# A change to a kernel

A Trainium2 kernel in raw Bass. Each change is traced through the code before it is run; then its result is given, and at the end why.

## The inputs

From the reference program:

~~~python
kernel_name = 'mk_seq_preln_d1_jaxref_r8_92be91'
_drawn_inputs = setup_inputs
def setup_inputs(seed: int=0):
    np.random.seed(seed)
    _w = jnp.asarray
    def _L0_attn_setup():
        import jax, jax.numpy as jnp
        import numpy as np
        B, L, D = (2, 256, 256)
        H, HK = (32, 8)
        HD = D // H
        W = 128
        key = jax.random.key(seed)
        ks = jax.random.split(key, 5)
        s = 1.0 / np.sqrt(D).astype(np.float32)
        return {'x': jax.random.normal(ks[0], (B, L, D), jnp.float32), 'wq': jax.random.normal(ks[1], (D, D), jnp.float32) * s, 'wk': jax.random.normal(ks[2], (D, HK * HD), jnp.float32) * s, 'wv': jax.random.normal(ks[3], (D, HK * HD), jnp.float32) * s, 'wo': jax.random.normal(ks[4], (D, D), jnp.float32) * s}
    _L0_attn_in = _L0_attn_setup()
    def _L0_ffn_setup():
        import jax, jax.numpy as jnp
        import numpy as np
        E, TOPK, H, I, NSH = (8, 2, 256, 640, 2)
        B, S = (2, 128)
        key = jax.random.key(seed)
        ks = jax.random.split(key, 8)
        sc = 0.02
        return {'x': jax.random.normal(ks[0], (B, S, H), dtype=jnp.float32), 'w_router': jax.random.normal(ks[1], (E, H), dtype=jnp.float32), 'wg': jax.random.normal(ks[2], (E, I, H), dtype=jnp.float32) * sc, 'wu': jax.random.normal(ks[3], (E, I, H), dtype=jnp.float32) * sc, 'wd': jax.random.normal(ks[4], (E, H, I), dtype=jnp.float32) * sc, 'sg': jax.random.normal(ks[5], (NSH, I, H), dtype=jnp.float32) * sc, 'su': jax.random.normal(ks[6], (NSH, I, H), dtype=jnp.float32) * sc, 'sd': jax.random.normal(ks[7], (NSH, H, I), dtype=jnp.float32) * sc}
    _L0_ffn_in = _L0_ffn_setup()
    _d = {'L0_attn_x': _L0_attn_in['x'], 'L0_attn_wq': _L0_attn_in['wq'], 'L0_attn_wk': _L0_attn_in['wk'], 'L0_attn_wv': _L0_attn_in['wv'], 'L0_attn_wo': _L0_attn_in['wo'], 'L0_ffn_w_router': _L0_ffn_in['w_router'], 'L0_ffn_wg': _L0_ffn_in['wg'], 'L0_ffn_wu': _L0_ffn_in['wu'], 'L0_ffn_wd': _L0_ffn_in['wd'], 'L0_ffn_sg': _L0_ffn_in['sg'], 'L0_ffn_su': _L0_ffn_in['su'], 'L0_ffn_sd': _L0_ffn_in['sd']}
    _x0 = _d['L0_attn_x']
    _d['L0_attn_x'] = jax.random.normal(jax.random.fold_in(jax.random.key(seed), 1), (2, 1024, 256), dtype=_x0.dtype)
    del _x0
    return _d
def setup_inputs(seed=0):
    import zlib
    import numpy as np
    out = dict(_drawn_inputs(seed))
    spreads = {}
    factors = {'L0_ffn_w_router': 3.41, 'L0_ffn_wg': 2.991, 'L0_ffn_wu': 2.963, 'L0_ffn_wd': 2.961}
    for name, (base, spread) in spreads.items():
        noise = np.random.default_rng([zlib.crc32(name.encode()), seed]).standard_normal(out[name].shape)
        drawn = base * np.exp(spread * noise) if base else spread * noise
        out[name] = jnp.asarray(drawn.astype(out[name].dtype))
    for name, factor in factors.items():
        out[name] = (out[name] * factor).astype(out[name].dtype)
    return out
~~~

## The kernel

This version passes the check below. Parts that the changes do not touch are left out, as marked.

~~~python
from contextlib import ExitStack
import numpy as np
import concourse.bass as bass
from concourse import mybir
P = 128
B, L, D = 2, 1024, 256
T = B * L
NT = T // P
H, KV, HD = 32, 8, 8
REP = H // KV
BAND = 128
E, TOPK, I, NSH = 8, 2, 640, 2
KD = D // P
KI = I // P
NC = 4
CT = T // NC
TPC = CT // P
NG = B * KV
# ... lines 19 to 21 left out
SCALE = 1.0 / float(np.sqrt(np.float32(HD)))
BOUNDED = 40.0
ROUNDING = 1.02
PARTS = 3
ROWS = PARTS * PARTS * HD
SHIFT_ROWS = 2
# ... lines 28 to 34 stand in the diff
BLOCKS, BW = KD + 1, 2 * I
assert KI * D == BW
WSLOTS = 4
PRODUCTS = ((0, 0), (0, 1), (1, 0))
# ... lines 39 to 41 left out
F32 = mybir.dt.float32
F32R = mybir.dt.float32r
BF16 = mybir.dt.bfloat16
I32 = mybir.dt.int32
# ... lines 46 to 77 stand in the diff
    shift_scr = nc.dram_tensor("shift_scr", [NG, SHIFT_ROWS, REP * KT, P], BF16).ap()
    w_scr = nc.dram_tensor("w_scr", [E * BLOCKS, P, 2, BW], F32).ap()
    o_scr = nc.dram_tensor("o_scr", [QC, NG, REP, 2 * HD, CT], F32).ap()
    xn_scr = nc.dram_tensor("xn_scr", [T + P, D], F32).ap()
    ctx = ExitStack()
    with ctx:
        def sb(name, shape, dt=F32):
            return ctx.enter_context(nc.sbuf_tensor(name, shape, dt))[tuple(slice(None) for _ in shape)]
        def sem(name):
            return ctx.enter_context(nc.semaphore(name))
        xres = sb("xres", [P, NT, D])
# ... lines 89 to 107 left out
        tile_ef = sb("tile_ef", [P, NTILE])
        tile_slot = sb("tile_slot", [P, NTILE], I32)
        tile_need = sb("tile_need", [P, NTILE], I32)
        tile_after = sb("tile_after", [P, NTILE], I32)
        tile_first = sb("tile_first", [P, NTILE])
        adds_before = sb("adds_before", [P, NTILE])
        last_pairs = sb("last_pairs", [P, 1], I32)
        tile_end = sb("tile_end", [P, E], I32)
        steps = sb("steps", [P, NTILE])
        tile_starts = sb("tile_starts", [P, NTILE + 1])
        prio = sb("prio", [P, NT, E])
# ... lines 119 to 124 stand in the diff
        fence = sb("fence", [P, 2 * WSLOT + ARENA])
        start = nc.sbuf_base - 4 * (2 * WSLOT + ARENA)
        def at(name, shape, dt, word):
            return nc.alloc_sbuf_tensor_at(name, shape, dt, offset=start + 4 * word)[tuple(slice(None) for _ in shape)]
        wr_all = at("wr_all", [P, WSLOTS, BLOCKS, 2, BW], F32R, 0)
        arena = at("arena", [P, ARENA], F32, 2 * WSLOT)
        X2, HSH = 2 * WSLOT, 2 * WSLOT + 2 * KD * T
        HR = 3
        x2T = at("x2T", [P, 2, KD, T], F32R, 2 * WSLOT + X2)
        hsh = at("hsh", [P, HR, 2, CT], F32R, 2 * WSLOT + HSH)
        w_staged = wr_all[:, 1, 1:3]
        parts = at("parts", [P, 2, 3, PARTS, CT], BF16, 0)
        top = [0]
        def carve(n):
            a = arena[:, top[0]:top[0] + n]
# ... lines 140 to 146 stand in the diff
        x1T = carve(2 * KD * CT).rearrange("p (s k t) -> p s k t", s=2, k=KD)
        rem = carve(2 * 3 * CT).rearrange("p (s m t) -> p s m t", s=2, m=3)
        assert top[0] <= ring_end
        top[0] = 0
        gqst = carve(REP * L // 2).bitcast(BF16).rearrange("p (h q) -> p h q", h=REP)
        gkst = carve(L // 2).bitcast(BF16)
        top[0] = WSLOT
        xnc = carve(TPC * D).rearrange("p (t d) -> p t d", d=D)
# ... lines 155 to 179 left out
        raw = at("raw", [P, 2, BW], F32, 2 * WSLOT + top[0])
# ... lines 181 to 184 left out
        vst = carve(2 * KT * 32).rearrange("p (s t c) -> p s t c", s=2, t=KT)
        qst = carve(2 * REP // 2 * L // 2).bitcast(BF16).rearrange("p (s h q) -> p s h q", s=2, h=REP // 2)
        kst = carve(2 * L // 2).bitcast(BF16).rearrange("p (s k) -> p s k", s=2)
# ... lines 188 to 200 left out
        osb = carve(QC * 512).rearrange("p (s q) -> p s q", s=QC)
# ... lines 202 to 209 left out
        ps = ctx.enter_context(nc.psum_tensor("ps", [P, 8, 512], F32))[:, :, :]
        w_in, const = sem("w_in"), sem("const")
        dve_step, pool_step = sem("dve_step"), sem("pool_step")
        a_xn, a_tp, a_xT, a_proj, a_v, a_vsb = (sem(n) for n in ("a_xn", "a_tp", "a_xT", "a_proj", "a_v", "a_vsb"))
        a_p0, a_rem, a_p1, a_p2 = (sem(n) for n in ("a_p0", "a_rem", "a_p1", "a_p2"))
        qk_stored = [sem("qk_stored0"), sem("qk_stored1")]
        shift_stored = sem("shift_stored")
        m_in, m_scores, m_free, m_t, m_shift = (sem(n) for n in ("m_in", "m_scores", "m_free", "m_t", "m_shift"))
# ... lines 218 to 224 stand in the diff
        r_exp, r_sel, r_rank, r_hot, r_table, r_tiles, r_index = (sem(n) for n in (
            "r_exp", "r_sel", "r_rank", "r_hot", "r_table", "r_tiles", "r_index"))
        w_raw, w_stored = [sem("w_raw0"), sem("w_raw1")], [sem("w_stored0"), sem("w_stored1")]
        w_hi, w_split, w_ready = sem("w_hi"), sem("w_split"), sem("w_ready")
        w_loaded = [sem(f"w_loaded{n}") for n in range(WSLOTS)]
        c_xlo, s_hi, s_split, e_xlo, e_hThi, r_pos, r_pos_hot, r_place = (sem(n) for n in (
            "c_xlo", "s_hi", "s_split", "e_xlo", "e_hThi", "r_pos", "r_pos_hot", "r_place"))
        s_gu, s_act, s_hid, s_down, s_out = (sem(n) for n in ("s_gu", "s_act", "s_hid", "s_down", "s_out"))
        e_in = [sem("e_in0"), sem("e_in1")]
        e_tx, e_xT, e_gu, e_act, e_hid, e_th, e_hT, e_mm, e_y = (sem(n) for n in (
            "e_tx", "e_xT", "e_gu", "e_act", "e_hid", "e_th", "e_hT", "e_mm", "e_y"))
        row_out = [sem(f"row_out{c}") for c in range(NC)]
        e_added = [sem("e_added0"), sem("e_added1")]
        y_free, now_ix = sem("y_free"), sem("now_ix")
        apart = sem("apart")
        ln_var, ln_sd = sem("ln_var"), sem("ln_sd")
        first_const, zero_ready, ident_ready = sem("first_const"), sem("zero_ready"), sem("ident_ready")
        x_in = [sem(f"x_in{c}") for c in range(NC)]
        a_sq, a_norm, u_norm, u_top, u_root, u_row, u_bias, u_flag = (sem(n) for n in (
            "a_sq", "a_norm", "u_norm", "u_top", "u_root", "u_row", "u_bias", "u_flag"))
        u_shift, u_step, a_normax = sem("u_shift"), sem("u_step"), sem("a_normax")
        band_ready = sem("band_ready")
# ... lines 247 to 249 left out
        A_DVE = A_LN
        C_DVE = 4 + TPC + 2 * TPC + 1 + TPC - 1
        QK_STORE = 16 * 3
        STACK_IN = 16 * 2 * PARTS
        PAIR_IN = 2 * (STACK_IN + 16)
        block = ctx.enter_context(nc.Block())
        def wait_apart(eng, what, value):
            eng.wait_ge(what, value)
            eng.sem_inc(apart, 1)
        def layernorm(eng, src, dst, base, n0, xn_done, round_):
            n = n0
            for t in range(TPC):
                nc.vector.bn_stats(stats[:, t, :], src(t)).then_inc(dve_step, 1)
                n += 1
            for t in range(TPC):
                wait_apart(eng, dve_step, base + n0 + t + 1)
                nc.vector.bn_aggr(meanvar[:, t, :], stats[:, t, :]).then_inc(dve_step, 1)
                n += 1
            eng.wait_ge(dve_step, base + n)
# ... lines 269 to 272 left out
            eng.wait_ge(dve_step, base + n)
# ... lines 274 to 291 left out
        def _(sp):
            for one in (*qk_stored, m_scores, shift_stored, *o_stored, c_proj, c_kept, m_shift, s_hid, s_out, e_xT,
                        e_hid, e_hT, e_y, e_xlo, e_mm, *w_stored, a_vsb, a_normax, c_lsb):
                sp.sem_inc(one, FIRST)
            sp.sem_inc(w_split, 2)
# ... lines 297 to 312 left out
            def load_stack(n, s):
                for half in range(2):
                    x0, r0 = half * (REP // 2 * L), half * HALF
                    for r, m in enumerate(PARTNERS):
                        sp.dma_start(qst[r0:r0 + m * HD, s, :, :],
                                     q_scr[0:m, ds(n, 1), :, x0:x0 + REP // 2 * L].rearrange("a o d x -> (o d) a x")) \
                            .then_inc(st_in[s], 16)
                        sp.dma_start(kst[r0:r0 + m * HD, s, :],
                                     k_scr[r, ds(n * HD, HD), :].unsqueeze(1).to_broadcast([HD, m, L])) \
                            .then_inc(st_in[s], 16)
                        r0 += m * HD
            for c in range(NC):
                b, qc = divmod(c, QC)
                for m in range(3):
                    sp.wait_ge(a_p2, c * 3 + m + 1)
                    r0, r = (b * (H * HD) + m * P, P) if m < 2 else (b * (KV * HD), KV * HD)
                    rows = (q_rows if m < 2 else k_scr)[:, r0:r0 + r, qc * CT:(qc + 1) * CT]
                    sp.dma_start(rows.rearrange("a r t -> r a t"), parts[0:r, qc, m, :, :]).then_inc(qk_stored[qc], 16)
# ... lines 331 to 337 left out
            def load_shift(n, s):
                for half in range(2):
                    r0, n0 = half * HALF + PAIR_ROWS, half * (REP // 2 * KT)
                    sp.dma_start(qst[r0:r0 + SHIFT_ROWS, s, :, :],
                                 shift_scr[ds(n, 1), :, n0:n0 + REP // 2 * KT, :]
                                 .rearrange("o a (h t) q -> (o a) h (t q)", h=REP // 2)).then_inc(st_in[s], 16)
            sp.wait_ge(u_flag, 1)
            with sp.If(sp.value_load(flag[0:1, 0:1], min_val=0, max_val=1) > 0):
                for qc in range(QC):
                    sp.wait_ge(qk_stored[qc], B * QK_STORE + FIRST)
                with sp.Fori(0, NG) as n:
                    sp.wait_ge(m_scores, n * (REP * KT) + FIRST)
# ... lines 350 to 353 left out
                sp.wait_ge(shift_stored, 32 + 16 * NG + FIRST)
                sp.wait_ge(m_scores, NG * REP * KT + FIRST)
# ... lines 356 to 367 left out
            def store_acc(n, qc):
                sp.wait_ge(acc_free, n * QC + (2 + qc + 1))
                for h in range(REP):
                    sp.dma_start(o_scr[qc, ds(n, 1), h, :, :].rearrange("o r t -> (o r) t"),
                                 osb[32 * h:32 * h + 2 * HD, qc, :]).then_inc(o_stored[qc], 16)
            def load_raw(n, blocks, first):
                for p in range(2):
                    sp.wait_ge(w_split, n * 2 + (p + 1))
                    sp.dma_start(raw[:, p, :], blocks[ds(n * 2 + (p - first), 1)].rearrange("o p n -> (o p) n")) \
                        .then_inc(w_raw[p], 16)
            def store_split(n):
                for p in range(2):
                    sp.wait_ge(w_split, n * 2 + (p + 3))
# ... lines 381 to 406 stand in the diff
                    for part, dst in ((0, numer), (1, denom)):
                        n0 = b * KV + k * (KV // 2)
                        sp.dma_start(dst[:, k, :], o_scr[qc, n0:n0 + KV // 2, :, part * HD:(part + 1) * HD, :]
# ... lines 410 to 416 stand in the diff
                sp.wait_ge(c_proj, c * 2 + FIRST)
                load_sums(c)
            sp.wait_ge(p_free, (NG + 1) * UNITS)
            for qc in range(QC):
                sp.wait_ge(o_stored[qc], 16 * REP * NG + FIRST)
            for p in range(2):
                sp.wait_ge(w_stored[p], 16 * SPLIT_PAIRS + FIRST)
            def load_expert(e):
                n = slot_of(e)
                for k in range(BLOCKS):
                    sp.dma_start(wr_all[:, n, k].rearrange("p w n -> p (w n)").bitcast(F32),
                                 w_scr[e * BLOCKS + k].rearrange("p w n -> p (w n)")).then_inc(w_loaded[n], 16)
                    sp.wait_ge(w_loaded[n], 16 * (e // WSLOTS * BLOCKS + k + 1))
                sp.sem_inc(w_ready, 1)
            load_expert(0)
            def store_rows(c):
                sp.wait_ge(s_out, c * TPC + TPC + FIRST)
                sp.dma_start(out[c * CT:(c + 1) * CT, :].rearrange("(t p) d -> p t d", p=P),
                             xres[:, c * TPC:(c + 1) * TPC, :]).then_inc(row_out[c], 16)
# ... lines 436 to 455 left out
        def _(pool):
            n = [0]
            def step(ins):
                n[0] += 1
                ins.then_inc(pool_step, 1)
                pool.wait_ge(pool_step, n[0])
            step(nc.gpsimd.memset(ident[:, :], 0.0))
            nc.gpsimd.affine_select(out=ident[:, :], in_=ident[:, :], compare_op=ALU.not_equal, fill=1.0, base=0,
                                    pattern=[[-1, P]], channel_multiplier=1).then_inc(ident_ready, 1)
# ... lines 465 to 469 left out
            for w, rows in enumerate((REP * HD, HD)):
                step(nc.gpsimd.affine_select(out=headsum[:, w, :], in_=headsum[:, w, :], compare_op=ALU.is_ge, fill=0.0,
                                             base=0, pattern=[[-rows, 32]], channel_multiplier=1))
                nc.gpsimd.affine_select(out=headsum[:, w, :], in_=headsum[:, w, :], compare_op=ALU.is_ge, fill=0.0,
                                        base=rows - 1, pattern=[[rows, 32]], channel_multiplier=-1) \
# ... lines 475 to 477 left out
            nc.gpsimd.memset(qst[:, :, :, :].bitcast(F32), 0.0).then_inc(const, 1)
            nc.gpsimd.memset(kst[:, :, :], 1.0).then_inc(const, 1)
            nc.gpsimd.memset(ones_row[:, :], 1.0).then_inc(const, 1)
            step(nc.gpsimd.memset(before[:, :], 1.0))
            nc.gpsimd.affine_select(out=before[:, :], in_=before[:, :], compare_op=ALU.is_gt, fill=0.0, base=0,
                                    pattern=[[1, P]], channel_multiplier=-1).then_inc(const, 1)
# ... lines 484 to 487 left out
            nc.gpsimd.iota(adds_before[:, :].rearrange("p (i a) -> p i a", a=2), [[16, NTILE // 2], [16, 2]], base=0,
                           channel_multiplier=0, allow_small_or_imprecise_dtypes=True).then_inc(const, 1)
# ... lines 490 to 495 left out
            nc.gpsimd.iota(tile_starts[:, :], [[P, NTILE + 1]], base=0, channel_multiplier=0,
# ... lines 497 to 499 left out
            nc.gpsimd.iota(prio[:, :, :], [[0, NT], [-1, E]], base=E, channel_multiplier=0,
                           allow_small_or_imprecise_dtypes=True).then_inc(const, 1)
            wide = (2 * KT - 1) * P
            step(nc.gpsimd.memset(bandmask[:, :], MASKED))
            step(nc.gpsimd.affine_select(out=bandmask[:, :], in_=bandmask[:, :], compare_op=ALU.is_gt, fill=0.0,
                                         base=(KT - 1) * P, pattern=[[-1, wide]], channel_multiplier=1))
# ... lines 506 to 521 stand in the diff
            def gather(j, p, n):
                need = pool.value_load(tile_need[0:1, ds(j, 1)], min_val=1, max_val=E)
                wait_apart(pool, w_ready, need)
                stage(now_from[:, p:p + 1], slot_from[:, ds(j, 1)], n)
# ... lines 526 to 528 left out
            def add(j, i, p, n):
                pool.wait_ge(e_y, j + 1 + FIRST)
                stage(now_to[:, p:p + 1], slot_to[:, ds(j, 1)], n)
                after = pool.value_load(tile_after[0:1, ds(j, 1)], min_val=16, max_val=16 * (NTILE // 2 + 1))
                wait_apart(pool, e_added[1 - p], after)
# ... lines 534 to 538 left out
                pool.sem_inc(y_free, 1)
# ... lines 540 to 554 left out
                    gather(j + 4, p, i * 4 + (p * 2 + 5))
                    add(j, i, p, i * 4 + (p * 2 + 6))
            pairs = for_pairs(pool, 2, pair_rows)
            for j in range(4):
# ... lines 559 to 565 stand in the diff
            def xT1_out(c):
                act.wait_ge(a_tp, c + 1)
                for k in range(KD):
                    nc.scalar.copy(x1T[:, c % 2, k, :], ps[:, k, :]).then_inc(a_xT, 1)
            def first_parts(c):
                qc = c % QC
                act.wait_ge(qk_stored[qc], c // QC * QK_STORE + FIRST)
                for m in range(3):
                    r = P if m < 2 else KV * HD
                    act.wait_ge(a_proj, c * 3 + m + 1)
                    nc.scalar.copy(parts[0:r, qc, m, 0, :], ps[0:r, 2 + m, :]).then_inc(a_p0, 1)
                    act.wait_ge(a_p0, c * 3 + m + 1)
                    nc.scalar.activation(squares[0:r, qc, m, :], parts[0:r, qc, m, 0, :], ACT.Square).then_inc(a_sq, 1)
                    act.wait_ge(a_rem, c * 3 + m + 1)
                    nc.scalar.copy(parts[0:r, qc, m, 1, :], rem[0:r, qc, m, :]).then_inc(a_p1, 1)
            for dst, w in ((wq_sb, wq), (wk_sb, wk), (wv_sb, wv), (wo_sb, wo), (wr_sb, wr)):
                act.dma_start(dst, w.rearrange("(k p) n -> p k n", p=P)).then_inc(w_in, 16)
# ... lines 583 to 588 left out
                    xT1_out(c + 1)
                if c + 2 < NC:
                    root(c + 3)
            act.wait_ge(u_top, 1)
# ... lines 593 to 605 stand in the diff
                    nc.scalar.copy(x2T[:, 0, k, ds(c * CT, CT)], ps[:, 6 + k, :]).then_inc(c_xT, 1)
                act.dma_start(xn_scr[ds(c * CT, CT), :].rearrange("(t p) d -> p t d", p=P), xnc).then_inc(c_kept, 16)
            STEPS = NSH * KI
            def shared(c, more):
# ... lines 610 to 624 left out
            nc.scalar.activation(rt[:, 0, :, :], logits[:, :, :], ACT.Exp, scale=-1.0).then_inc(r_exp, 1)
# ... lines 626 to 640 left out
            def pair(i):
                for p in range(2):
                    j = i * 2 + p
                    hT_out(j, p)
                    gate(j + 1, 1 - p)
                    xT_out(j + 2, p)
# ... lines 647 to 652 left out
        def _(dve):
            dve.sem_inc(m_free, 2)
            dve.sem_inc(a_p1, 3)
            dve.sem_inc(acc_free, 2)
            dve.sem_inc(y_free, 1)
# ... lines 658 to 661 left out
            def last_parts(c):
                b, qc = divmod(c, QC)
                for m in range(3):
                    r = P if m < 2 else KV * HD
                    dve.wait_ge(a_p0, c * 3 + m + 1)
                    nc.vector.tensor_tensor(rem[0:r, qc, m, :], ps[0:r, 2 + m, :], parts[0:r, qc, m, 0, :],
                                            ALU.subtract).then_inc(a_rem, 1)
                    dve.wait_ge(a_p1, c * 3 + (m + 1 + 3))
                    nc.vector.tensor_tensor(parts[0:r, qc, m, 2, :], rem[0:r, qc, m, :], parts[0:r, qc, m, 1, :],
                                            ALU.subtract).then_inc(a_p2, 1)
# ... lines 672 to 704 left out
            nc.vector.tensor_copy(shift_fill, ps[:, 7, 128:129].to_broadcast([P, 512])).then_inc(u_bias, 1)
            base = NC * A_DVE
            dve.wait_ge(u_flag, 2)
            with dve.If(dve.value_load(flag[0:1, 0:1], min_val=0, max_val=1) > 0):
                dve.wait_ge(band_ready, 1)
                with dve.Fori(0, NG) as g:
                    for q in range(REP * KT):
                        wait_apart(dve, m_scores, g * (REP * KT) + (q + 1) + FIRST)
                        w0 = (KT - 1 - q % KT) * P
                        nc.vector.tensor_tensor_reduce(
                            out=maxjunk[:, q % 2, :], in0=ps[:, 2 * (q % 2):2 * (q % 2) + 2, :].rearrange("p b n -> p (b n)"),
                            in1=bandmask[:, w0:w0 + L], scale=1.0, scalar=-3.0e38, op0=ALU.add, op1=ALU.max,
# ... lines 717 to 719 left out
                    nc.vector.tensor_scalar(shift[0:REP * KT, 0, :], ps[0:REP * KT, 7, 0:P], -1.0, None, ALU.mult) \
                        .then_inc(m_step, 1)
                    dve.wait_ge(m_step, g + 1)
                    nc.vector.scalar_tensor_tensor(out=shift[0:REP * KT, 1, :], in0=ps[0:REP * KT, 7, 0:P], scalar=-1.0,
                                                   in1=shift[0:REP * KT, 0, :], op0=ALU.mult, op1=ALU.subtract) \
                        .then_inc(m_shift, 1)
# ... lines 726 to 759 stand in the diff
            INVERT = 4
            def invert(c, i):
                if i == 0:
                    dve.wait_ge(c_in, c * 64 + 64)
                n = CT // INVERT
                nc.vector.reciprocal(denom[:, :, i * n:(i + 1) * n], denom[:, :, i * n:(i + 1) * n]).then_inc(dve_step, 1)
            def normalize(c):
                dve.wait_ge(dve_step, c * C_DVE + (first_base + INVERT))
# ... lines 768 to 780 left out
            def xT_copy(c):
# ... lines 782 to 785 left out
                nc.vector.tensor_tensor(x2T[:, 1, :, ds(c * CT, CT)], xTc, x2T[:, 0, :, ds(c * CT, CT)].bitcast(F32),
                                        ALU.subtract).then_inc(c_xlo, 1)
# ... lines 788 to 793 left out
            def shared(c, more, routing=()):
                if more:
                    invert(c + 1, 0)
                for q in range(STEPS):
# ... lines 798 to 801 left out
                    nc.vector.tensor_tensor(hsh[:, q % HR, 1, :], hsf[:, q % 2, :], hsh[:, q % HR, 0, :].bitcast(F32),
                                            ALU.subtract).then_inc(s_split, 1)
# ... lines 804 to 807 left out
                    if more and q == 4:
                        new_rows(c + 1)
                    if more and q == 7:
                        xT_copy(c + 1)
                    if more and q == 9:
                        logits_out(c + 1)
                    if not more and q < len(routing):
                        routing[q]()
                dve.wait_ge(s_down, c + 1)
# ... lines 817 to 826 stand in the diff
            with dve.Fori(0, NC - 1) as c:
                shared(c, True)
            base += NC * C_DVE
            count = [base]
# ... lines 831 to 834 left out
            score, eq, first, second, s2, sel, pre = (rt[:, i] for i in range(1, 8))
# ... lines 836 to 873 left out
            def count_tiles():
# ... lines 875 to 880 left out
                pair = [end0, end1]
# ... lines 882 to 889 left out
            def place():
# ... lines 891 to 961 left out
            def xT_low(j, p):
                dve.wait_ge(e_xT, j + 1 + FIRST)
                nc.vector.tensor_tensor(xsT[:, p, 1], ps[:, 7, 0:D].rearrange("p (k t) -> p k t", k=KD),
                                        xsT[:, p, 0].bitcast(F32), ALU.subtract).then_inc(e_xlo, 1)
# ... lines 966 to 992 left out
        def _(pe):
# ... lines 994 to 1036 left out
            with pe.If(pe.value_load(flag[0:1, 0:1], min_val=0, max_val=1) > 0):
                with pe.Fori(0, NG) as n:
                    pe.wait_ge(m_in, n * STACK_IN + STACK_IN)
                    for h in range(REP):
                        for qt in range(KT):
                            q = h * KT + qt
                            pe.wait_ge(m_free, n * (REP * KT) + (q + 1))
                            for half in range(2):
                                last = nc.tensor.matmul(ps[:, 2 * (q % 2) + half, :], gqst[0:ROWS, h, qt * P:(qt + 1) * P],
                                                        gkst[0:ROWS, half * 512:(half + 1) * 512], start=True, stop=True)
                            last.then_inc(m_scores, 1)
                    pe.wait_ge(m_free, n * (REP * KT) + (REP * KT + 2))
# ... lines 1049 to 1098 stand in the diff
                pe.wait_ge(c_lsb, c + FIRST)
                for t in range(TPC):
                    for k in range(KD):
                        last = nc.tensor.matmul(ps[:, 6 + t // 2, t % 2 * D:(t % 2 + 1) * D],
# ... lines 1103 to 1120 left out
            def ranks():
# ... lines 1122 to 1124 left out
                nc.tensor.matmul(ps[:, 7, 0:NT * E], onesb[:, :], sel, start=True, stop=True).then_inc(r_rank, 1)
# ... lines 1126 to 1146 left out
            def shared_down(c, q):
                if q == 0:
                    pe.wait_ge(s_out, c * TPC + FIRST)
# ... lines 1150 to 1159 left out
            def shared(c, more):
# ... lines 1161 to 1180 left out
            pe.wait_ge(w_split, (E + NSH) * BLOCKS + 2)
# ... lines 1182 to 1185 left out
            def routed_xT(j, p, half):
                pe.wait_ge(e_in[p], half * 16 + 16)
# ... lines 1188 to 1240 left out
            def pair_of_tiles(i):
# ... lines 1242 to 1246 left out
                _, slot_3 = routed_rest(j + 1, 1, lambda: slot_2, i + 1, lambda: slot_tile(j + 3))
                routed_down(j + 1, 1, slot_1)
                routed_up_first(j + 3, 1, slot_3)
            pe.wait_ge(s_out, NC * TPC + FIRST)
# ... lines 1251 to 1256 left out
def kernel(**inputs):
# ... lines 1258 to 1277 left out
    args = [nc.dram_tensor(k, v.shape, mybir.dt.from_np(v.dtype), kind="ExternalInput").ap() for k, v in arrays.items()]
    args.append(nc.dram_tensor("out", (T + P, D), F32, kind="ExternalOutput").ap())
# ... lines 1280 to 1282 left out
~~~

## The check

Each version is built for the chip and then run in the instruction-level simulator with its race detector on. The run must end, and the outputs must be finite and agree with the reference within bounds. A version can fail by a data race, a semaphore race, a deadlock, NaN or inf, wrong values, a read of memory that it has not written, or a refusal by the build. The simulator fills memory that was never written with NaN and refuses most reads of bytes that still belong to an earlier tile.

## Change 1, to the kernel above

~~~diff
--- before.py
+++ after.py
@@ -28,7 +28,6 @@
 PARTNERS = (3, 2, 2)
 PAIR_ROWS = HD * sum(PARTNERS)
 HALF = P // 2
-HEAD_ORDER = (0, 2, 1, 3)
 assert PAIR_ROWS + SHIFT_ROWS <= HALF
 NTILE = TOPK * T // P + E
 NSLOT = NTILE * P
@@ -46,32 +45,73 @@
 U32 = mybir.dt.uint32
 ds = bass.ds
 QC, KT = L // 512, L // P
-UNITS = QC * KT
-CHUNKS = UNITS * REP
-GROUP = 3
-GROUPS = [(c, min(GROUP, CHUNKS - c)) for c in range(0, CHUNKS, GROUP)]
-NGR = len(GROUPS)
 FIRST = 1
-RING = 24
+QP, QW = L // (2 * P), 2 * P
+RING = 12
+BUFS = 3
 LAG = 3
 def slot_of(e):
     return (e + 2) % WSLOTS
-def unit_of(c):
-    return c // REP
-def last_group(u):
-    return (u * REP + REP - 1) // GROUP
-def masked_tiles(u):
-    qc, kt = divmod(u, KT)
-    return [(qt - qc * TPC, qt == kt) for qt in (kt, kt + 1) if qc * TPC <= qt < (qc + 1) * TPC]
-MASK_OPS = sum(len(masked_tiles(u)) for u in range(UNITS))
-def masks_until(u):
-    return sum(len(masked_tiles(v)) for v in range(u + 1))
-def freed_by(k):
-    c, m = GROUPS[k]
-    back = [(0, unit_of(a - RING)) if a >= RING else (1, unit_of(a + (CHUNKS - 1 - a) // RING * RING))
-            for a in range(c, c + m)]
-    same = [u for b, u in back if b == 0]
-    return (0, max(same)) if same else (1, max(u for _, u in back))
+def tiles_of(a):
+    masked = [2 * a] + ([2 * a - 1] if a else []) + [2 * a + 1]
+    return masked + [kt for kt in range(KT) if kt not in masked]
+UNIT = [(a, kt) for a in range(QP) for kt in tiles_of(a)]
+UNITS = len(UNIT)
+def source_of(a):
+    return a * KT
+def below_of(a):
+    return a * KT + 1
+def own_of(a):
+    return a * KT + (2 if a else 1)
+SOURCES = [source_of(a) for a in range(1, QP)]
+EXP_NO = {k: i for i, k in enumerate(k for k in range(UNITS) if k not in SOURCES)}
+NEXP = len(EXP_NO)
+MERGE_NO = {own_of(0): 0}
+for _a in range(1, QP):
+    MERGE_NO[below_of(_a)], MERGE_NO[own_of(_a)] = 2 * _a - 1, 2 * _a
+NMERGE = len(MERGE_NO)
+def buffers():
+    buf, turn = [], [0, 1, 2]
+    for k in range(UNITS):
+        if k % KT == 3 and k // KT in (1, 3):
+            i, j = (k - 3) % BUFS, (k - 2) % BUFS
+            turn[i], turn[j] = turn[j], turn[i]
+        buf.append(turn[k % BUFS])
+    return buf
+BUF = buffers()
+SLOT = [k % RING for k in range(UNITS)]
+def tenant_before(k, place):
+    for v in range(k - 1, -1, -1):
+        if place[v] == place[k]:
+            return 0, v
+    for v in range(UNITS - 1, -1, -1):
+        if place[v] == place[k]:
+            return 1, v
+def value_order():
+    order, at = [], [[] for _ in range(UNITS)]
+    for a in range(QP):
+        x = a * KT
+        ready = (x + 2, x + 3) if a == 0 else (x + 1, x + 3)
+        later = (x + 1, x + 4) if a == 0 else (x + 2, x + 4)
+        for j, units in ((x + 3, ready), (x + 6, (x,)), (x + 7, later), (x + 9, (x + 5, x + 6)), (x + 11, (x + 7,))):
+            order += units
+            back, j = divmod(j, UNITS)
+            for u in units:
+                if j == 3 and back:
+                    at[j].insert(0, (back, u))
+                else:
+                    at[j].append((back, u))
+    for j in range(UNITS):
+        at[j].sort(key=lambda v: (-v[0], order.index(v[1])))
+    return {k: i for i, k in enumerate(order)}, at
+VALUE_NO, VALUES_AT = value_order()
+MASK_OPS = 3 + 4 * (QP - 1)
+def masks_before(k):
+    a, kt = UNIT[k]
+    m = 3 + 4 * (a - 1)
+    if a == 0:
+        return {0: 2, 1: 3}.get(kt)
+    return {below_of(a): m + 2, source_of(a): m + 3, own_of(a): m + 4}.get(k)
 def build(nc, x, wq, wk, wv, wo, wr, wexp, wsh, out):
     q_scr = nc.dram_tensor("q_scr", [PARTS, NG, HD, REP * L], BF16).ap()
     k_scr = nc.dram_tensor("k_scr", [PARTS, NG * HD, L], BF16).ap()
@@ -119,6 +159,8 @@
         selb = sb("selb", [P, NT, E], BF16)
         before = sb("before", [P, P], BF16)
         onesb = sb("onesb", [P, P], BF16)
+        keep_own = sb("keep_own", [P, P])
+        keep_below = sb("keep_below", [P, P])
         WEXP = BLOCKS * BW
         WSLOT = 2 * WEXP
         ARENA = 29952
@@ -140,7 +182,7 @@
             top[0] += n
             assert top[0] <= ARENA, top[0]
             return a
-        prob = carve(RING * 512).rearrange("p (c q) -> p c q", c=RING)
+        prob = carve(RING * REP * QW).rearrange("p (c h q) -> p c h q", c=RING, h=REP)
         ring_end = top[0]
         top[0] = 0
         xn1 = carve(2 * TPC * D).rearrange("p (s t d) -> p s t d", s=2, d=D)
@@ -218,7 +260,7 @@
         m_step = sem("m_step")
         st_in = [sem("st_in0"), sem("st_in1")]
         s_ready, s_free, masked, p_free, acc_free = (sem(n) for n in ("s_ready", "s_free", "masked", "p_free", "acc_free"))
-        v_staged = sem("v_staged")
+        v_staged, merged, keep_ready = sem("v_staged"), sem("merged"), sem("keep_ready")
         o_stored = [sem("o_stored0"), sem("o_stored1")]
         c_in, c_oT, c_proj, c_xn, c_kept, c_tp = (sem(n) for n in ("c_in", "c_oT", "c_proj", "c_xn", "c_kept", "c_tp"))
         c_xT, c_xTc, c_lg, c_lsb = (sem(n) for n in ("c_xT", "c_xTc", "c_lg", "c_lsb"))
@@ -381,26 +423,31 @@
                     sp.dma_start(w_scr[ds(n * 2 + p, 1)].rearrange("o p w n -> (o p) (w n)"),
                                  w_staged[:, p].rearrange("p w n -> p (w n)").bitcast(F32)).then_inc(w_stored[p], 16)
             SPLIT_PAIRS = E * BLOCKS // 2
-            def pair_io(n, s, split, more):
-                if split == "experts":
+            def load_next(n):
+                if isinstance(n, int) and n >= SPLIT_PAIRS:
+                    load_raw(n, wsh, E * BLOCKS)
+                else:
                     load_raw(n, wexp, 0)
-                elif split == "shared":
-                    load_raw(n, wsh, E * BLOCKS)
+            def group_io(n, s, split, following, more):
                 store_acc(n, 0)
+                if split:
+                    store_split(n)
+                if following:
+                    load_next(n + 1)
                 if more:
-                    sp.wait_ge(s_ready, n * NGR + NGR)
+                    sp.wait_ge(s_ready, n * UNITS + UNITS)
                     load_pair(n + 2, s)
-                if split == "experts":
-                    store_split(n)
                 store_acc(n, 1)
             sp.wait_ge(band_ready, 1)
+            load_next(0)
             for qc in range(QC):
                 sp.wait_ge(qk_stored[qc], B * QK_STORE + FIRST)
-            with sp.Fori(0, SPLIT_PAIRS // 2) as it:
+            LOOPED = SPLIT_PAIRS // 2 - 1
+            with sp.Fori(0, LOOPED) as it:
                 for s in range(2):
-                    pair_io(it * 2 + s, s, "experts", True)
-            for n in range(SPLIT_PAIRS, NG - 1):
-                pair_io(n, n % 2, "shared", n + 2 < NG)
+                    group_io(it * 2 + s, s, True, True, True)
+            for n in range(2 * LOOPED, NG - 1):
+                group_io(n, n % 2, n < SPLIT_PAIRS, n + 1 < NG - 1, n + 2 < NG)
             def load_sums(c):
                 b, qc = divmod(c, QC)
                 for k in range(KD):
@@ -410,7 +457,7 @@
                                      .rearrange("n h d t -> (n h) d t")).then_inc(c_in, 16)
             sp.wait_ge(o_stored[0], 16 * REP * KV + FIRST)
             load_sums(0)
-            pair_io(NG - 1, 1, None, False)
+            group_io(NG - 1, 1, False, False, False)
             for c in range(1, NC):
                 b, qc = divmod(c, QC)
                 sp.wait_ge(o_stored[qc], 16 * REP * KV * (b + 1) + FIRST)
@@ -506,16 +553,38 @@
             nc.gpsimd.affine_select(out=bandmask[:, :], in_=bandmask[:, :], compare_op=ALU.is_ge, fill=0.0,
                                     base=BAND - (KT - 1) * P, pattern=[[1, wide]], channel_multiplier=-1) \
                 .then_inc(band_ready, 1)
+            for keep, own in ((keep_own, True), (keep_below, False)):
+                step(nc.gpsimd.memset(keep[:, :], 1.0))
+                nc.gpsimd.affine_select(out=keep[:, :], in_=keep[:, :], compare_op=ALU.is_ge if own else ALU.is_gt, fill=0.0,
+                                        base=0, pattern=[[-1 if own else 1, P]], channel_multiplier=1 if own else -1) \
+                    .then_inc(keep_ready, 1)
+            def keep_part(dst, src, own):
+                nc.gpsimd.affine_select(
+                    out=dst, in_=src, compare_op=ALU.is_ge if own else ALU.is_gt, fill=0.0, base=0,
+                    pattern=[[0, REP], [-1 if own else 1, P]], channel_multiplier=1 if own else -1).then_inc(masked, 1)
+            def exp_done(n, k):
+                wait_apart(pool, s_free, n * NEXP + (BUFS + EXP_NO[k] + 1))
+            def mask_pair(n, a):
+                left, right = slice(0, P), slice(P, QW)
+                both, own = prob[:, SLOT[source_of(a)]], prob[:, SLOT[own_of(a)]]
+                if a == 0:
+                    exp_done(n, source_of(a))
+                    keep_part(both[:, :, left], both[:, :, left], True)
+                else:
+                    below = prob[:, SLOT[below_of(a)]]
+                    back, v = tenant_before(source_of(a), SLOT)
+                    pool.wait_ge(p_free, n * UNITS + (UNITS * (1 - back) + VALUE_NO[v] + 1))
+                    exp_done(n, below_of(a))
+                    keep_part(both[:, :, left], below[:, :, left], True)
+                    wait_apart(pool, masked, n * MASK_OPS + (3 + 4 * (a - 1) + 1))
+                    keep_part(below[:, :, left], below[:, :, left], False)
+                exp_done(n, own_of(a))
+                keep_part(both[:, :, right], own[:, :, right], False)
+                wait_apart(pool, masked, n * MASK_OPS + (3 + 4 * (a - 1) + 3 if a else 2))
+                keep_part(own[:, :, right], own[:, :, right], True)
             with pool.Fori(0, NG) as n_:
-                for u in range(UNITS):
-                    for qt, own in masked_tiles(u):
-                        wait_apart(pool, s_free, n_ * NGR + (2 + last_group(u) + 1))
-                        c0 = u * REP % RING
-                        ap = prob[:, c0:c0 + REP, qt * P:(qt + 1) * P]
-                        last = nc.gpsimd.affine_select(
-                            out=ap, in_=ap, compare_op=ALU.is_ge if own else ALU.is_gt, fill=0.0, base=0,
-                            pattern=[[0, REP], [-1 if own else 1, P]], channel_multiplier=1 if own else -1)
-                        last.then_inc(masked, 1)
+                for a in range(QP):
+                    mask_pair(n_, a)
             def stage(dst, src, n):
                 nc.gpsimd.tensor_copy(dst, src).then_inc(now_ix, 1)
                 wait_apart(pool, now_ix, n)
@@ -559,7 +628,7 @@
                 add(pairs * 2 + j, pairs + j // 2, j % 2, pairs * 4 + (j + 5))
         @block.scalar
         def _(act):
-            act.sem_inc(s_free, 2)
+            act.sem_inc(s_free, BUFS)
             def root(n):
                 act.wait_ge(ln_var, n)
                 nc.scalar.activation(rstd[:, :], rstd[:, :], ACT.Sqrt).then_inc(ln_sd, 1)
@@ -593,13 +662,20 @@
             nc.scalar.activation(norm_row[0:1, 3:4], norm_row[0:1, 2:3], ACT.Sqrt).then_inc(u_root, 1)
             act.sem_inc(p_free, UNITS)
             for n in range(NG):
-                for k, (c, m) in enumerate(GROUPS):
-                    back, u = freed_by(k)
-                    act.wait_ge(p_free, n * UNITS + (UNITS * (1 - back) + u + 1))
-                    act.wait_ge(s_ready, n * NGR + (k + 1))
-                    nc.scalar.activation(
-                        prob[:, c % RING:c % RING + m, :], ps[:, 3 * (k % 2):3 * (k % 2) + m, :], ACT.Exp,
-                        scale=SCALE).then_inc(s_free, 1)
+                for k in EXP_NO:
+                    back, v = tenant_before(k, SLOT)
+                    act.wait_ge(p_free, n * UNITS + (UNITS * (1 - back) + VALUE_NO[v] + 1))
+                    act.wait_ge(s_ready, n * UNITS + (k + 1))
+                    if k in MERGE_NO:
+                        act.wait_ge(merged, n * NMERGE + (MERGE_NO[k] + 1))
+                    score = ps[:, 2 * BUF[k]:2 * BUF[k] + 2, :]
+                    if k == source_of(0):
+                        nc.scalar.activation(prob[:, SLOT[k], :, 0:P],
+                                             score.rearrange("p b (h q) -> p (b h) q", q=QW)[:, :, 0:P], ACT.Exp,
+                                             scale=SCALE).then_inc(s_free, 1)
+                    else:
+                        nc.scalar.activation(prob[:, SLOT[k], :, :].rearrange("p h q -> p (h q)"),
+                                             score.rearrange("p b x -> p (b x)"), ACT.Exp, scale=SCALE).then_inc(s_free, 1)
             def x2_out(c):
                 act.wait_ge(c_tp, c + 1)
                 for k in range(KD):
@@ -726,34 +802,57 @@
             def stage_values(g, s):
                 nc.vector.tensor_copy(vst[:, s, :, :], vaug[:, ds(g, 1), :, :].rearrange("p o t c -> p (o t) c")) \
                     .then_inc(v_staged, 1)
-            def pair_out(g, s, more):
-                for qc in range(QC):
-                    dve.wait_ge(p_free, g * UNITS + (UNITS + (qc + 1) * KT))
-                    dve.wait_ge(o_stored[qc], g * (16 * REP) + FIRST)
-                    nc.vector.tensor_copy(osb[:, qc, :], ps[:, 6 + qc, :]).then_inc(acc_free, 1)
-                if more:
-                    stage_values(g + 2, s)
-            def split(n, into, stored):
-                for p in range(2):
-                    hi, lo = into(p)
-                    dve.wait_ge(w_raw[p], n * 16 + 16)
-                    wait_apart(dve, w_stored[p], n * 16 + FIRST if stored is None else stored)
-                    nc.vector.tensor_copy(hi, raw[:, p, :]).then_inc(w_hi, 1)
-                    dve.wait_ge(w_hi, n * 2 + (p + 1))
-                    nc.vector.tensor_tensor(lo, raw[:, p, :], hi.bitcast(F32), ALU.subtract).then_inc(w_split, 1)
+            def acc_out(g, qc):
+                dve.wait_ge(p_free, g * UNITS + (UNITS + (qc + 1) * (UNITS // QC)))
+                dve.wait_ge(o_stored[qc], g * (16 * REP) + FIRST)
+                nc.vector.tensor_copy(osb[:, qc, :], ps[:, 6 + qc, :]).then_inc(acc_free, 1)
+            def half_of(k, right):
+                part = slice(P, QW) if right else slice(0, P)
+                return ps[:, 2 * BUF[k]:2 * BUF[k] + 2, :].rearrange("p b (h q) -> p (b h) q", q=QW)[:, :, part]
+            def merge_left(g, a):
+                wait_apart(dve, s_ready, g * UNITS + (below_of(a) + 1))
+                nc.vector.copy_predicated(half_of(below_of(a), False),
+                                          keep_own[:, :].bitcast(I32).unsqueeze(1).to_broadcast([P, REP, P]),
+                                          half_of(source_of(a), False)).then_inc(merged, 1)
+            def merge_right(g, a):
+                wait_apart(dve, s_ready, g * UNITS + (own_of(a) + 1))
+                nc.vector.copy_predicated(half_of(own_of(a), True),
+                                          keep_below[:, :].bitcast(I32).unsqueeze(1).to_broadcast([P, REP, P]),
+                                          half_of(source_of(a), True)).then_inc(merged, 1)
+            def merge_pair(g, a):
+                merge_left(g, a)
+                merge_right(g, a)
+            def split(n, p, into, stored):
+                hi, lo = into(p)
+                dve.wait_ge(w_raw[p], n * 16 + 16)
+                wait_apart(dve, w_stored[p], n * 16 + FIRST if stored is None else stored)
+                nc.vector.tensor_copy(hi, raw[:, p, :]).then_inc(w_hi, 1)
+                dve.wait_ge(w_hi, n * 2 + (p + 1))
+                nc.vector.tensor_tensor(lo, raw[:, p, :], hi.bitcast(F32), ALU.subtract).then_inc(w_split, 1)
             SPLIT_PAIRS = E * BLOCKS // 2
             def shared_place(n, p):
                 j, block = divmod(n * 2 + p - E * BLOCKS, BLOCKS)
                 return wr_all[:, j, block, 0, :], wr_all[:, j, block, 1, :]
+            def group(g, s, into, stored, more):
+                split(g, 0, into, stored)
+                merge_pair(g, 1)
+                split(g, 1, into, stored)
+                merge_pair(g, 2)
+                acc_out(g, 0)
+                merge_pair(g, 3)
+                merge_right(g + 1, 0)
+                acc_out(g, 1)
+                if more:
+                    stage_values(g + 2, s)
             stage_values(0, 0)
             stage_values(1, 1)
+            dve.wait_ge(keep_ready, 2)
+            merge_right(0, 0)
             with dve.Fori(0, SPLIT_PAIRS // 2) as it:
                 for s in range(2):
-                    split(it * 2 + s, lambda p: (w_staged[:, p, 0, :], w_staged[:, p, 1, :]), None)
-                    pair_out(it * 2 + s, s, True)
+                    group(it * 2 + s, s, lambda p: (w_staged[:, p, 0, :], w_staged[:, p, 1, :]), None, True)
             for n in range(SPLIT_PAIRS, NG - 1):
-                split(n, lambda p: shared_place(n, p), 16 * SPLIT_PAIRS + FIRST)
-                pair_out(n, n % 2, n + 2 < NG)
+                group(n, n % 2, lambda p: shared_place(n, p), 16 * SPLIT_PAIRS + FIRST, n + 2 < NG)
             def x_rows(c, t):
                 return xres[:, ds(c * TPC + t, 1), :].rearrange("p o d -> p (o d)")
             first_base = base
@@ -817,10 +916,16 @@
                 for t in range(TPC):
                     nc.vector.tensor_tensor(x_rows(c, t), x_rows(c, t), ps[:, 4 + t // 2, t % 2 * D:(t % 2 + 1) * D],
                                             ALU.add).then_inc(s_out, 1)
-            for i in range(INVERT):
-                invert(0, i)
+            merge_pair(NG - 1, 1)
+            merge_pair(NG - 1, 2)
+            acc_out(NG - 1, 0)
+            invert(0, 0)
+            invert(0, 1)
+            merge_pair(NG - 1, 3)
+            invert(0, 2)
+            invert(0, 3)
             normalize(0)
-            pair_out(NG - 1, 1, False)
+            acc_out(NG - 1, 1)
             new_rows(0)
             xT_copy(0)
             logits_out(0)
@@ -1049,50 +1154,67 @@
                     pe.wait_ge(m_shift, n + FIRST)
                     nc.tensor.transpose(ps[0:REP * KT, 7, 0:P], rowmax[:, :], ident[:, :]).then_inc(m_t, 1)
                 pe.wait_ge(m_shift, NG + FIRST)
-            def scores(n, s, half, k):
+            def scores(n, s, turn, k):
                 if k == 0:
-                    pe.wait_ge(st_in[s], half * PAIR_IN + PAIR_IN)
-                pe.wait_ge(s_free, n * NGR + (k + 1))
-                c0, m = GROUPS[k]
-                for c in range(c0, c0 + m):
-                    u, i = divmod(c, REP)
-                    qc, kt = divmod(u, KT)
-                    half, h = divmod(HEAD_ORDER[i], REP // 2)
+                    pe.wait_ge(st_in[s], turn * PAIR_IN + PAIR_IN)
+                back, v = tenant_before(k, BUF)
+                if v in EXP_NO:
+                    pe.wait_ge(s_free, n * NEXP + (BUFS - back * NEXP + EXP_NO[v] + 1))
+                if v in (source_of(a) for a in range(QP)):
+                    a = UNIT[v][0]
+                    pe.wait_ge(merged, n * NMERGE + (MERGE_NO[own_of(a)] + 1))
+                a, kt = UNIT[k]
+                for half in range(2):
                     r0 = half * HALF
-                    last = nc.tensor.matmul(ps[:, 3 * (k % 2) + c - c0, :], kst[r0:r0 + HALF, s, kt * P:(kt + 1) * P],
-                                            qst[r0:r0 + HALF, s, h, qc * 512:(qc + 1) * 512], start=True, stop=True)
+                    last = nc.tensor.matmul(ps[:, 2 * BUF[k] + half, :], kst[r0:r0 + HALF, s, kt * P:(kt + 1) * P],
+                                            qst[r0:r0 + HALF, s, :, a * QW:(a + 1) * QW], start=True, stop=True)
                 last.then_inc(s_ready, 1)
-            def values(n, s, u):
-                qc, kt = divmod(u, KT)
-                pe.wait_ge(s_free, n * NGR + (2 + last_group(u) + 1))
-                if masked_tiles(u):
-                    pe.wait_ge(masked, n * MASK_OPS + masks_until(u))
-                if u == 0:
+            def values(n, s, k):
+                a, kt = UNIT[k]
+                qc, no = a // 2, VALUE_NO[k]
+                if k in EXP_NO:
+                    pe.wait_ge(s_free, n * NEXP + (BUFS + EXP_NO[k] + 1))
+                if masks_before(k):
+                    pe.wait_ge(masked, n * MASK_OPS + masks_before(k))
+                if no == 0:
                     pe.wait_ge(v_staged, n + 1)
-                if kt == 0:
+                if no % (UNITS // QC) == 0:
                     pe.wait_ge(acc_free, n * QC + (qc + 1))
                 for h in range(REP):
-                    last = nc.tensor.matmul(ps[32 * h:32 * h + 32, 6 + qc, :], vst[:, s, kt, :],
-                                            prob[:, (u * REP + HEAD_ORDER.index(h)) % RING, :], start=(kt == 0), stop=(kt == KT - 1))
+                    last = nc.tensor.matmul(ps[32 * h:32 * h + 32, 6 + qc, a % 2 * QW:(a % 2 + 1) * QW], vst[:, s, kt, :],
+                                            prob[:, SLOT[k], h, :], start=(no % KT == 0), stop=(no % KT == KT - 1))
                 last.then_inc(p_free, 1)
-            def pair(n, half, s, last):
-                u = 0
-                for k in range(NGR):
-                    ahead = k + LAG
-                    if ahead < NGR:
-                        scores(n, s, half, ahead)
-                    elif not last:
-                        scores(n + 1, 1 - s, half + s, ahead - NGR)
-                    while u < UNITS and last_group(u) == k:
-                        values(n, s, u)
-                        u += 1
+            def turn_of(n, s, turn, j, before, after):
+                ahead = j + LAG
+                if ahead < UNITS:
+                    scores(n, s, turn, ahead)
+                elif after:
+                    scores(n + 1, 1 - s, turn + s, ahead - UNITS)
+                for back, k in VALUES_AT[j]:
+                    if not back:
+                        values(n, s, k)
+                    elif before:
+                        values(n - 1, 1 - s, k)
+            SPILL = 1 + max(j for j in range(UNITS) if any(back for back, _ in VALUES_AT[j]))
+            def group(n, s, turn):
+                for j in range(SPILL, UNITS):
+                    turn_of(n, s, turn, j, True, True)
+                for j in range(SPILL):
+                    turn_of(n + 1, 1 - s, turn + s, j, True, True)
             for k in range(LAG):
                 scores(0, 0, 0, k)
+            for j in range(SPILL):
+                turn_of(0, 0, 0, j, False, True)
             with pe.Fori(0, NG // 2 - 1) as it:
-                pair(it * 2, it, 0, False)
-                pair(it * 2 + 1, it, 1, False)
-            pair(NG - 2, NG // 2 - 1, 0, False)
-            pair(NG - 1, NG // 2 - 1, 1, True)
+                group(it * 2, 0, it)
+                group(it * 2 + 1, 1, it)
+            group(NG - 2, 0, NG // 2 - 1)
+            for j in range(SPILL, UNITS):
+                turn_of(NG - 1, 1, NG // 2 - 1, j, True, False)
+            for j in range(SPILL):
+                for back, k in VALUES_AT[j]:
+                    if back:
+                        values(NG - 1, 1, k)
             pe.wait_ge(acc_free, 2 + NG * QC)
             def project(c):
                 pe.wait_ge(c_oT, c + 1)
~~~

### Trace

1. Hunks in order.
- Constants: `HEAD_ORDER` and the group helpers go; `UNIT`, `EXP_NO`, `MERGE_NO`, `BUF`, `SLOT`, `VALUES_AT` arrive.
- SBUF: `keep_own`, `keep_below`; `prob` becomes 12 x 4 x 256.
- Semaphores `merged`, `keep_ready`.
- SP: `load_next` prefetches raw weights one group ahead.
- Pool: keep masks and `mask_pair`.
- ACT: `s_free` starts at 3, 29 exps per group.
- DVE: `copy_predicated` merges in PSUM between splits; tail reordered.
- PE: 256-column query units, three two-bank score buffers, delayed values.

2. Tables. KT=8, QP=4, UNITS=32. Pair 0 tiles: 0,1,2..7; pair 1: 2,1,3,0,4..7. Sources 8,16,24 get no exp, so NEXP=29. MERGE_NO is 1:0, 9:1, 10:2, 17:3, 18:4, 25:5, 26:6. BUF: units 0..10 run 0,1,2; the swap at 11 gives 11:0, 12:2, 13:1; then 16:1, 17:0, 18:2, 19:1; 24:2, 25:1, 26:0; the swap at 27 gives 27:1, 28:2, 29:0, 30:1, 31:2. The next group starts at buffer 0, after unit 29.

3. Is the mask split right? Own keeps p>=q, below keeps q>p: exact complements. `merge_left` puts source scores where `keep_own` holds into the below tile's left half. After one exp, Pool copies the p>=q part into the source slot and keeps q>p in the below slot. The right half does the same with own and `keep_below`. For pair 0 there is no tile below, and its left half is exped directly. Every other tile was unmasked before and remains so. The values agree.

4. Are score buffers released late enough? Unit 3 follows unit 0 and waits for exp 0 and `merged` 7n+1. Unit 12 follows source 8 and waits for `merged` 7n+3, which is `merge_right`. Unit 19 follows 16 (7n+5); 28 follows 24 (7n+7). Unit 11 follows 9, whose exp waited for its merge. Wrap: unit 0 follows 29, threshold 29n+3-29+26+1 = 29n+1; at n=0 the initial 3 meets 1, 2 and 3. Closed by `tenant_before(k, BUF)`.

5. Can `prob` be overwritten early? Slot k%12. Unit 12 takes slot 0 after value 0, unit 20 takes 8 after value 8, next-group unit 0 takes 0 after unit 24. `p_free` starts at 32, so back=0 adds 32 and back=1 adds none, matching the PE's count in value order. Source slots are written by Pool after its own `p_free` wait. For pair 0 the right half of slot 0 is covered by ACT's wait, through `exp_done(n, source_of(a))`.

6. Mask counts. Pair 0 issues three operations: source needs 2, own needs 3. Later pairs have m=3+4(a-1): below m+2, source m+3, own m+4. Total 15. Pool's in-place operations follow the read of the same half by a `masked` wait; values wait for the matching count. Each Q7 serves its own partitions, and these selects stay in one partition.

7. Do the accumulators break? Value order is 2,3,0,1,4,5,6,7, then 9,11,8,10,12..15, and so on. Each pair's eight are contiguous. Pairs 0 and 1 share bank 6 in columns 0:256 and 256:512. The Trainium skill's PSUM page says `first_mm` clears bits over bank x quadrant but leaves data. Pair 0 is finished when pair 1's `start` is issued, so nothing accumulates on cleared bits. `acc_free` gates numbers 0 and 16; `acc_out` waits for 16 and 32 values.

8. PE coverage. Prologue: scores 0..2, turns 0..3 of group 0. Seven loop trips cover groups 0..13 and the spill into 14; the static call covers 14, and the final turns 4..31 cover 15. VALUES_AT[1] holds old 29,30; VALUES_AT[3] holds old 31, then 2,3. The tail issues 29,30,31. `turn + s` gives the right `st_in` count.

9. Is there a cycle at the wrap? DVE's `acc_out(g, 1)` needs value 31 at turn 3 of g+1. Before it, PE issues scores 3..6; unit 3 needs the next group's merge 0, which DVE issues first by `merge_right(g + 1, 0)`. Exp 5 needs value 29, issued at turn 1; exp 7 needs value 31, turn 3; scores 10 needs exp 7 at turn 7. No cycle. In mid group `acc_out(g, 0)` needs value 15 at turn 19, by which PE has scored through 22; unit 19 needs pair 2's merge, which precedes it. Unit 27 needs pair 3's merge, only at turn 24.

10. Weight prefetch. `load_raw(n+1)` waits for `w_split` 2n+3+p, reached by both splits of n before `acc_out(n,0)`. The loop covers n=0..9, loading through 10; static trips load 11 from `wexp` and 12..14 from `wsh`, blocks 0..5. `store_split` runs for n<12, and the final `w_split` is 32. The first load now precedes the `qk_stored` waits; whether `raw` overlaps an earlier buffer depends on omitted carve lines. `ring_end` stays 12288 words.

11. DVE tail. `invert(0, 0)` waits for `c_in`, loaded after `store_acc(14, 1)`; that needs nothing later from DVE. Pair 3's merge follows, and the number of `dve_step` increments before `normalize` is still four.

12. Operands. `copy_predicated` has one PSUM data input, an SBUF int32 view of 1.0/0.0 as predicate and an fp32 PSUM output; that respects the one-PSUM-input rule. `wait_ge(keep_ready, 2)` covers both masks. Scores use a [64,2,256] moving operand into 512 columns of one bank: counts agree, within 512. Whether the builder wants matching ranks is not shown. The two 64-row halves write different banks. SBUF grows by 1 KiB; the total cannot be formed.

13. Is any bank touched by two engines at once? For pairs 1..3, ACT does not read source banks and waits for `merged` on the others. For pair 0, exp 0 reads columns 0:128 of every 256 in banks 0 and 1, waiting for `s_ready` 32n+1. `merge_right(n,0)` reads the other halves of those banks, waiting only for 32n+2. Nothing orders these two reads. The skill's PSUM page counts read with read as a collision on silicon. They touch disjoint columns and neither writes those banks, so no memory value has a racing writer; whether the check counts two reads is not shown.

14. Semaphores. `merged` comes only from DVE, `masked` from Pool, `s_free` from ACT with its start value. `p_free` gets its 32 from ACT before ACT's first exp, and PE's first value waits for an exp. No rival increments.

15. Weighing: counts, slots and order all close. The riskiest access is the read-read pair in banks 0 and 1; next come the unseen space total and the early raw load. The riskiest new write, scores over a source buffer, is closed by `pe.wait_ge(merged, n * NMERGE + (MERGE_NO[own_of(a)] + 1))`. The forecast is a pass, with a bank conflict as the main alternative.

Verdict before the run: it passes the check (chance of passing: 69 in 100).

### Result

The version failed with a data race.

~~~text
PsumBankConflict: PSUM bank conflict (core 0): DVE READ(ps) and the earlier Activation READ(ps) both use PSUM bank 0, partitions 0-31, and nothing orders them: the earlier instruction is Activation instruction #55 and engine DVE is only synchronized with Activation instructions through #54.
Prior Instruction I-1553 : ACT Activation wait:S[s_ready]>=1 out=[dt.float32@arena_50_set:[[29952, 128], [256, 4], [1, 128]]] in=[dt.float32@ps_set:[[4096, 128], [256, 4], [1, 128]], 0, 0.3535533966440824, 0] func=ActivationFunctionType.Exp  update:S[s_free]++1
Current Instruction I-3708 : DVE CopyPredicated out=[dt.float32@ps_set+1152:[[4096, 128], [256, 4], [1, 128]]] in=[dt.int32@keep_below_set:[[128, 128], [0, 4], [1, 128]], dt.float32@ps_set+128:[[4096, 128], [256, 4], [1, 128]]]  update:S[merged]++1
~~~

## Trying a fix

Step 13 found it: Activation #55 is exp 0 of group 0 (`s_ready` >= 1, `ps` columns 0:128), and `CopyPredicated` is `merge_right(0, 0)`, reading `ps` from 128 and writing bank 2 from 1152. DVE must wait for that exp's `s_free` increment, in every group.

~~~diff
--- before.py
+++ after.py
@@ -816,4 +816,6 @@
                                           half_of(source_of(a), False)).then_inc(merged, 1)
             def merge_right(g, a):
+                if a == 0:
+                    dve.wait_ge(s_free, g * NEXP + (BUFS + EXP_NO[source_of(0)] + 1))
                 wait_apart(dve, s_ready, g * UNITS + (own_of(a) + 1))
                 nc.vector.copy_predicated(half_of(own_of(a), True),
~~~

Threshold 29g+4 counts the initial 3, all earlier groups' exps and exp 0, so both reads of banks 0 and 1 are ordered. Exp 0 needs old value 24, issued at turn 30, and no merge of its own group; unit 3 waits afterwards, so no cycle arises. Later pairs' sources have no exp. The remaining risk is a fault hidden behind this one, such as the early raw load over omitted carves. A pass is likely. Chance of passing: 80 in 100.

The patched version passed the check.

The run confirms that the wait on `s_free` removes the reported conflict and that no further fault follows under the check; the patched version was not run on a chip. It cures the fault by ordering exp 0 before `merge_right(g, 0)`, and gives up their overlap. DVE's later `acc_out(g, 1)` gets no new order from it: it waits for value 31, which PE issues after score 3 of the next group, and that score already waited for exp 0 of that group.

## Why change 1 failed

The PSUM page of the Trainium skill decides the case: two engines may not use one bank in one quadrant at once, and reads against reads on disjoint columns are included. Before the change only ACT read the score banks 0 to 5 in this loop, while DVE's `pair_out` read banks 6 and 7, so no order between their reads was needed.

On a chip (not run), overlapping reads raise `PSUM_COLLISION` and mostly return wrong data, so the fault harms there too whenever they coincide.

The trace in hindsight. Step 13 found the exact pair, the banks and the missing order ("Nothing orders these two reads"), and even cited the page that calls read with read a collision. It then retreated to "whether the check counts two reads is not shown", and step 15 turned that into a pass. The remark that no value has a racing writer does not help: the hazard is the shared bank, and the page reports wrong data for colliding readers. The printed code made the finding certain: `merge_right` had no wait on `s_free`, and score 1, whose `s_ready` count it awaits, is issued without a wait for exp 0 of its group.

The early raw load and the unseen space total, named as further risks, remain in the patched version and did not fail.

To carry over. When a change makes a second engine read or write a PSUM bank and quadrant that another engine already uses, look for an order between the two accesses, in either direction, that rests on the completion of the earlier one. A wait on the matmul that filled some tile does not order two readers of one bank and quadrant, even on disjoint columns, unless that matmul was issued behind a wait for the earlier reader.
